# A change to a kernel

A Trainium2 kernel in Tile for eight cores. Each change is traced through the code before it is run; then its result is given, and at the end why.

## The inputs

From the reference program:

~~~python
kernel_name = 'mk_prb_d2_jaxref_r8_5742ad'
~~~

The reference program's inputs, by name, type and shape, before any split over the cores:

~~~text
L0_attn_X: bfloat16 [2, 1024, 512]
L0_attn_Wq: bfloat16 [512, 512]
L0_attn_Wk: bfloat16 [512, 128]
L0_attn_Wv: bfloat16 [512, 128]
L0_attn_Wo: bfloat16 [512, 512]
L0_ffn_W: bfloat16 [512, 512]
L0_ffn_bias: bfloat16 [512]
L0_ffn_A: bfloat16 [16, 16, 512]
L0_ffn_Bf: bfloat16 [16, 512, 16]
L0_ffn_coeffs: bfloat16 [16]
L0_ffn_scales: bfloat16 [16]
L1_attn_bv_q: bfloat16 [4, 128]
L1_attn_bv_k: bfloat16 [4, 128]
L1_attn_bv_v: bfloat16 [4, 128]
L1_ffn_router_w: bfloat16 [512, 16]
L1_ffn_router_b: bfloat16 [16]
L1_ffn_router_bias: bfloat16 [16]
L1_ffn_ew1: bfloat16 [16, 512, 128]
L1_ffn_eb1: bfloat16 [16, 128]
L1_ffn_ew2: bfloat16 [16, 512, 128]
L1_ffn_eb2: bfloat16 [16, 128]
L1_ffn_ew3: bfloat16 [16, 128, 512]
L1_ffn_eb3: bfloat16 [16, 512]
L1_ffn_sw1: bfloat16 [512, 256]
L1_ffn_sb1: bfloat16 [256]
L1_ffn_sw2: bfloat16 [512, 256]
L1_ffn_sb2: bfloat16 [256]
L1_ffn_sw3: bfloat16 [256, 512]
L1_ffn_sb3: bfloat16 [512]
~~~

## The kernel

This version passes the check below. Parts that the changes do not touch are left out, as marked.

~~~python
from contextlib import ExitStack
import ml_dtypes
import numpy as np
import concourse.bass as bass
from concourse import mybir
F32 = mybir.dt.float32
BF16 = mybir.dt.bfloat16
I32 = mybir.dt.int32
ALU = mybir.AluOpType
ACTF = mybir.ActivationFunctionType
AX = mybir.AxisListType
GROUPS = [list(range(8))]
NEG = -1.0e30
SHIFT = 300.0
def input_shard_spec():
    eight = ("core_a", "core_b", "hbm")
    return {"L0_ffn_W": (eight, None), "L0_ffn_Bf": (None, eight, None)}
def _tables():
    j = np.arange(64)
    inv = 1.0 / 10000.0 ** (np.arange(8, dtype=np.float32) / 8)
    rope = np.zeros((8, 2, 128, 32), np.float32)
    small = np.zeros((8, 2, 128, 16), np.float32)
    diag = np.zeros((8, 128, 32), np.float32)
    p = np.arange(128)
    for r in range(8):
        for g in range(2):
            t = np.concatenate([8 * (j + 64 * g) + r] * 2)
            bt = p // 64
            ang = t[:, None].astype(np.float32) * inv[None, :]
            rope[r, g, :, 0:8] = np.cos(ang)
            rope[r, g, :, 8:16] = np.cos(ang)
            rope[r, g, :, 16:24] = -np.sin(ang)
            rope[r, g, :, 24:32] = np.sin(ang)
            key = np.tile(np.arange(8), 2)
            bk = np.repeat(np.arange(2), 8)
            ok = (key[None, :] <= t[:, None]) & (bk[None, :] == bt[:, None])
            small[r, g] = np.where(ok, 0.0, NEG)
        kk = 8 * (p % 16) + p // 16
        qq = 8 * np.arange(16) + r
        ok = kk[:, None] <= qq[None, :]
        diag[r, :, 0:16] = np.where(ok, 3.0e38, 0.0)
        diag[r, :, 16:32] = np.where(ok, 1.0, 0.0)
    ident = np.eye(128, dtype=np.float32)
    er = np.zeros((16, 256), np.float32)
    for e in range(16):
        er[e, e * 16 : e * 16 + 16] = 1.0
    bones = np.zeros((128, 2, 128), np.float32)
    for r in range(2):
        bones[r, r, :] = 1.0
    iota = (16.0 - np.arange(16, dtype=np.float32))[None, :]
    bf = ml_dtypes.bfloat16
    masks = np.concatenate([small[:, 0], small[:, 1], diag], axis=2)
    return (
        np.ascontiguousarray(rope.transpose(0, 2, 1, 3)).reshape(8, 128, 64),
        masks.astype(bf),
        ident.astype(bf),
        er,
        bones.reshape(128, 256).astype(bf),
        iota,
    )
def kernel(tc, ins, outs):
    nc = tc.nc
    out = outs[0]
    pe, dve, act, pool, sp = nc.tensor, nc.vector, nc.scalar, nc.gpsimd, nc.sync
    tabs = [nc.inline_tensor(a, name=f"tab{i}") for i, a in enumerate(_tables())]
    rope_t, mask_t, ident_t, er_t, bones_t, iota_t = tabs
    ET = mybir.EngineType
    with ExitStack() as ctx:
        cst = ctx.enter_context(tc.tile_pool(name="cst", bufs=1))
        wk = ctx.enter_context(tc.tile_pool(name="wk", bufs=2))
        pp = ctx.enter_context(tc.tile_pool(name="pp", bufs=5))
        psS = ctx.enter_context(tc.tile_pool(name="psS", bufs=2, space=bass.MemoryType.PSUM))
        psM = ctx.enter_context(tc.tile_pool(name="psM", bufs=2, space=bass.MemoryType.PSUM))
        psO = ctx.enter_context(tc.tile_pool(name="psO", bufs=1, space=bass.MemoryType.PSUM))
        psY = ctx.enter_context(tc.tile_pool(name="psY", bufs=1, space=bass.MemoryType.PSUM))
        ctx.enter_context(tc.manual_schedule(engines={ET.PE, ET.DVE, ET.Activation, ET.SP, ET.Pool}))
        pid = nc.sync.partition_id()
        def sb(shape, dt, name, tag=None, bufs=1):
            return cst.tile(shape, dt, name=name, tag=tag or name, bufs=bufs)
        early = tc.tile_pool(name="early", bufs=1)
        ea = early.__enter__()
        late = []
        def eb(shape, dt, name, tag=None, bufs=1):
            return ea.tile(shape, dt, name=name, tag=tag or name, bufs=bufs)
        def lb(shape, dt, name, tag=None, bufs=1):
            if not late:
                early.__exit__(None, None, None)
                late.append(ctx.enter_context(tc.tile_pool(name="late", bufs=1, reuse_waits="tile")))
            return late[0].tile(shape, dt, name=name, tag=tag or name, bufs=bufs)
        def mtile(shape, dt):
            return psM.tile(shape, dt, name="m", tag="m")
        heavy = []
        def load(out_ap, in_ap, depth=None):
            ins_ = sp.dma_start(out=out_ap, in_=in_ap)
            if depth:
                if len(heavy) >= depth:
                    tc.add_manual_dep(
                        ins_.ins, heavy[-depth].ins.name,
                        mybir.DependencyInfo(mybir.DependencyClass.Sync, mybir.DependencyReason.DATA), reason="queue depth")
                heavy.append(ins_)
            return ins_
        xq = [eb([128, 512], BF16, f"xq{g}") for g in range(2)]
        xr = ins["L0_attn_X"][:, :, :].rearrange("b (i r) d -> r b i d", r=8)
        ident = sb([128, 128], BF16, "ident")
# ... lines 105 to 109 left out
        def load_x(g):
            for b in range(2):
                sp.dma_start(
                    out=xq[g][64 * b : 64 * b + 64, :], in_=xr[bass.ds(pid, 1), b, 64 * g : 64 * g + 64, :].rearrange("o i d -> (o i) d"))
# ... lines 114 to 118 left out
        sp.dma_start(out=wq[:], in_=ins["L0_attn_Wq"][:, :].rearrange("(p k) n -> p k n", k=4))
        sp.dma_start(out=rope[:], in_=rope_t[bass.ds(pid, 1), :, :].rearrange("o p f -> (o p) f"))
        sp.dma_start(out=maskb[:], in_=mask_t[bass.ds(pid, 1), :, :].rearrange("o p f -> (o p) f"))
        qs = [eb([128, 2, 4, 4, 32], BF16, f"qs{g}") for g in range(2)]
        ks = [eb([128, 8, 32], BF16, f"ks{g}") for g in range(2)]
        vp = [sb([128, 2, 4, 8, 32], BF16, f"vp{g}") for g in range(2)]
# ... lines 125 to 127 left out
        b3 = sb([32, 512], BF16, "b3")
        ones = sb([128, 1], BF16, "ones")
        gm = [sb([128, 8], F32, f"gm{g}") for g in range(2)]
        gt = [sb([128, 32], BF16, f"gt{g}") for g in range(2)]
        pool.memset(nhalf[:], -0.5)
        half = sb([128, 1], BF16, "half")
        pool.memset(half[:], 0.5)
        def clear_kq(g):
            dve.memset(ks[g][:], 0.0)
            dve.memset(ks[g][:, :, 16:17], 1.0)
            dve.memset(qs[g][:], 0.0)
        def clear_v(g, eng):
            eng.memset(vp[g][:], 0.0)
            eng.memset(vp[g][:, :, :, :, 16:17], 1.0)
        clear_kq(0)
        kz = eb([128, 2, 4, 16], BF16, "kz")
        wz = sb([128, 512], BF16, "wz")
        dve.memset(wz[:], 0.0)
        def warm(n):
            wp = psS.tile([128, 2, 512], F32, name="S", tag="S")
            for i in range(n):
                pe.matmul(wp[:, i % 2, :], wz[:, 0:128], wz[:], start=True, stop=True, skip_group_check=True)
        def dm(n, place="Y"):
            wp = (psY if place == "Y" else psO).tile([128, 512], F32, name="dm", tag=place)
            for i in range(n):
                pe.matmul(wp[:], wz[:, 0:128], wz[:], start=True, stop=True, skip_group_check=True)
        warm(14)
        dve.memset(kz[:], 0.0)
        clear_v(0, dve)
        clear_kq(1)
        pool.memset(ones[:], 1.0)
        for g in range(2):
            pool.memset(gm[g][:], -3.0e38)
            pool.memset(gt[g][:], 0.0)
            pool.memset(gt[g][:, 16:17], 1.0)
        pool.memset(ones1[:], 1.0)
        pool.memset(btile[:], 0.0)
        pool.memset(b3[:], 0.0)
        pool.tensor_tensor(out=idhalf[:], in0=ident[:], in1=half[:].to_broadcast([128, 128]), op=ALU.mult)
# ... lines 167 to 172 left out
        kr = [sb([128, 2, 2, 4, 8, 16], BF16, f"kr{g}") for g in range(2)]
        qT0 = [eb([128, 2, 4, 128], BF16, f"qT0{g}") for g in range(2)]
        qT = [sb([128, 2, 4, 128], BF16, f"qT{g}") for g in range(2)]
# ... lines 176 to 178 left out
        def ln_bn(x_ap, name):
            st = wk.tile([128, 6], F32, name=name + "_st")
            dve.bn_stats(out=st[:], in_=x_ap)
            return st
        def ln_rs(st, name):
            mv = wk.tile([128, 2], F32, name=name + "_mv")
            dve.bn_aggr(out=mv[:], in_=st[:])
            ve = wk.tile([128, 1], F32, name=name + "_ve")
            dve.tensor_scalar(out=ve[:], in0=mv[:, 1:2], scalar1=1e-5, scalar2=None, op0=ALU.add)
            rs = wk.tile([128, 1], F32, name=name + "_rs")
            pool.tensor_tensor(out=rs[:], in0=ve[:], in1=nhalf[:], op=ALU.pow)
            return mv, rs
        def ln_stats(x_ap, name):
            return ln_rs(ln_bn(x_ap, name), name)
        def ln_apply(x_ap, out_ap, mv, rs):
            dve.tensor_scalar(out=out_ap, in0=x_ap, scalar1=mv[:, 0:1], scalar2=rs[:], op0=ALU.subtract, op1=ALU.mult)
        def xn_transpose(g):
            tp = mtile([128, 4, 128], BF16)
            xv = xn[g][:].rearrange("p (c k) -> p k c", k=4)
            for c in range(4):
                pe.transpose(tp[:, c, :], xv[:, c, :], ident[:])
            act.copy(out=xnT[g][:], in_=tp[:])
        def do_rope(src, n, g, outs4, name, hold=None):
            cosA = rope[:, 32 * g : 32 * g + 16]
            sinA = rope[:, 32 * g + 16 : 32 * g + 32]
            t1 = ea.tile([128, n, 16], F32, name=name + "_t1", tag="rt1", bufs=2)
            t2 = ea.tile([128, n, 16], F32, name=name + "_t2", tag="rt2", bufs=2)
# ... lines 206 to 213 left out
        def kv_proj(g):
            kv = mtile([128, 2, 128], F32)
            for n in range(2):
                for c in range(4):
                    pe.matmul(kv[:, n, :], xnT[g][:, c, :], wkv[:, n, c, :], start=(c == 0), stop=(c == 3))
            return kv
        def k_rope(g, kv):
            def fin(t1, t2):
                dve.tensor_tensor(out=ks[g][:, :, 0:16], in0=t1[:], in1=t2[:], op=ALU.add)
            do_rope(kv[:, 0, :], 8, g, fin, "rk")
            act.copy(out=vown[g][:], in_=kv[:, 1, :])
        def k_transpose(g):
            tp = mtile([128, 2, 128], BF16)
            for h in range(2):
                pe.transpose(tp[:, h, :], ks[g][:, 4 * h : 4 * h + 4, :].rearrange("p k d -> p (k d)"), ident[:])
            act.copy(out=kown[g][:], in_=tp[:])
        def kv_gather(g):
            with tc.collective(replica_groups=GROUPS, shared_outs=[kg[g][:], vg[g][:]], sems=2) as cc:
                i1 = cc.remote_dma_broadcast_einops(
                    kg[g][:].rearrange("p r h i -> p r (h i)"), kown[g][:].rearrange("p h i -> p (h i)"),
                    remote_sem=cc.sems[0], repeat="R p f -> S p R f")
                i2 = cc.remote_dma_broadcast_einops(
                    vg[g][:], vown[g][:], remote_sem=cc.sems[1], repeat="R (k r) f -> S (R r) k f", sizes={"r": 16})
                cc.wait_inc(cc.sems[0], i1, acquire=[kg[g][:]])
                cc.wait_inc(cc.sems[1], i2, acquire=[vg[g][:]])
        def k_unpack(g, b, hs=(0, 1)):
            for h in hs:
                dve.tensor_copy(
                    out=kr[g][:, b, h].rearrange("p k r i -> p r k i"),
                    in_=kg[g][:, :, h, 64 * b : 64 * b + 64].rearrange("p r (k i) -> p r k i", k=4))
        def v_unpack(g):
            dve.tensor_copy(
                out=vp[g][:, :, :, :, 0:16].rearrange("p b k h d -> p (b k) h d"),
                in_=vg[g][:].rearrange("p k (h d) -> p k h d", d=16))
        def q_transpose(g, dst, h, eng):
            tp = mtile([128, 4, 128], BF16)
            for gg in range(4):
                pe.transpose(tp[:, gg, :], qs[g][:, h, gg, :, :].rearrange("p s d -> p (s d)"), ident[:])
            if eng is act:
                act.copy(out=dst[:, h], in_=tp[:])
            else:
                dve.tensor_copy(out=dst[:, h], in_=tp[:])
        def q_proj(g):
            qp = (psO, psY)[g].tile([128, 512], F32, name="qp", tag="OY"[g])
            for c in range(4):
                pe.matmul(qp[:], xnT[g][:, c, :], wq[:, c, :], start=(c == 0), stop=(c == 3))
            return qp
        def q_rope(g, qp, hold=None):
            def fin(t1, t2):
                for h in range(2):
                    o4 = qs[g][:, h, :, :, 0:16].rearrange("p g s d -> p s g d")
                    a4 = t1[:, 16 * h : 16 * h + 16, :].rearrange("p (s g) d -> p s g d", s=4)
                    b4 = t2[:, 16 * h : 16 * h + 16, :].rearrange("p (s g) d -> p s g d", s=4)
                    dve.tensor_tensor(out=o4, in0=a4, in1=b4, op=ALU.add)
            do_rope(qp[:], 32, g, fin, "rq", hold)
        def first_keys():
            for s in range(4):
                rows = slice(32 * s, 32 * s + 32)
                dve.tensor_copy(
                    out=kz[rows, :, s, :].rearrange("p h (b r) -> p h b r", b=2),
                    in_=kg[0][rows, :, :, :].rearrange("p r h (b i) -> p h b r i", b=2)[:, :, :, :, 0])
        def shift_scores(g):
            S = mtile([128, 8, 64], F32)
            pe.matmul(
                S[:].rearrange("p a (s k) -> p (a s) k", s=4), ident[:],
                maskb[:, 16 * g : 16 * g + 16].unsqueeze(1).to_broadcast([128, 32, 16]),
                start=True, stop=False, skip_group_check=True)
            for hg in range(8):
                pe.matmul(
                    S[:, hg, :], qT0[g][:, hg // 4, hg % 4, :], kz[:, hg // 4].rearrange("p s k -> p (s k)"),
                    start=False, stop=True, skip_group_check=True)
            return S
        def shift_write(g, h, S):
            hs = slice(4 * h, 4 * h + 4)
            dve.tensor_reduce(
                out=cmax[g][:, hs], in_=S[:, hs].rearrange("p a (s k) -> p a s k", s=4), axis=AX.X, op=ALU.max)
            dve.tensor_scalar(
                out=qs[g][:, h, :, :, 16], in0=cmax[g][:, hs], scalar1=SHIFT, scalar2=-1.0, op0=ALU.add, op1=ALU.mult)
# ... lines 292 to 308 left out
        def ffn_a():
            wps = mtile([128, 2], F32)
            for c in range(2):
                pe.matmul(wps[:, c : c + 1], er[:, c * 128 : (c + 1) * 128], cwf[:], start=True, stop=True)
            dve.tensor_copy(out=wer[:], in_=wps[:])
        def ffn_b():
            tpb = mtile([128, 2, 64], BF16)
            for c in range(2):
                pe.transpose(tpb[:, c, :], bfs[:, 8 * c : 8 * c + 8, :].rearrange("o e r -> o (e r)"), ident[0:64, 0:64])
            for c in range(2):
                dve.tensor_scalar(out=bft[:, c, :], in0=tpb[:, c, :], scalar1=wer[:, c : c + 1], scalar2=None, op0=ALU.mult)
        wfh = []
        def ffn_c(half):
# ... lines 322 to 333 left out
            with tc.collective(replica_groups=GROUPS, shared_outs=[wfg[:]], sems=1) as cc:
                i1 = cc.remote_dma_broadcast_einops(
                    wfg[:].rearrange("p r d o -> p r (d o)"), wfo[:].rearrange("p d o -> p (d o)"),
                    remote_sem=cc.sems[0], repeat="R p f -> S p R f")
                cc.wait_inc(cc.sems[0], i1, acquire=[wfg[:]])
        def ffn_x(g, half):
            fp = mtile([128, 256], F32)
            cs = slice(256 * half, 256 * half + 256)
            for c in range(4):
                pe.matmul(fp[:].rearrange("p (r o) -> p r o", r=4), xnT[g][:, c, :], wfg[:, 4 * half : 4 * half + 4, c, :], start=(c == 0), stop=(c == 3))
            dve.tensor_tensor(out=xF[g][:, cs], in0=fp[:], in1=xF[g][:, cs], op=ALU.add)
# ... lines 345 to 387 left out
        sp.dma_start(out=gate_u[:], in_=kg[1][0:1, 7, 0, 0:16])
        D = 4
        wo = sb([128, 4, 512], BF16, "wo")
# ... lines 391 to 394 left out
        for n, nm in enumerate(("q", "k", "v")):
# ... lines 396 to 409 left out
        for n, nm in enumerate(("sw1", "sw2")):
# ... lines 411 to 415 left out
        for ep in range(8):
# ... lines 417 to 426 left out
        def bind_0():
            dve.scalar_tensor_tensor(
                out=ab[:], in0=bvT[:].rearrange("p n h -> p (n h)"), scalar=-1.0, in1=bvT[:].rearrange("p n h -> p (n h)"), op0=ALU.mult, op1=ALU.max)
        def bind_a():
            ap_ = mtile([128, 12], F32)
            pe.matmul(ap_[:], onesq[:], ab[:], start=True, stop=True)
            dve.tensor_copy(out=al[:].rearrange("p n h -> p (n h)"), in_=ap_[:])
            sg = eb([128, 2, 4], F32, "sg")
            dve.tensor_scalar(out=sg[:], in0=bvT[:, 0:2, :], scalar1=0.0, scalar2=2.0, op0=ALU.is_ge, op1=ALU.mult)
            dve.tensor_scalar(out=sg[:], in0=sg[:], scalar1=-1.0, scalar2=None, op0=ALU.add)
            qk2 = eb([128, 4], F32, "qk2")
            cst_scale = float(128.0**-0.5 * 4.0 * 0.5 / (128.0 * 128.0))
            dve.tensor_tensor(out=qk[:], in0=sg[:, 0, :], in1=sg[:, 1, :], op=ALU.mult)
            dve.tensor_tensor(out=qk2[:], in0=al[:, 0, :], in1=al[:, 1, :], op=ALU.mult)
            dve.scalar_tensor_tensor(out=qk[:], in0=qk[:], scalar=cst_scale, in1=qk2[:], op0=ALU.mult, op1=ALU.mult)
        def bind_b():
            sgv = eb([128, 512], F32, "sgv")
            dve.tensor_scalar(out=sgv[:], in0=bvB[:], scalar1=0.0, scalar2=2.0, op0=ALU.is_ge, op1=ALU.mult)
            alv = eb([128, 4], F32, "alv")
            dve.tensor_scalar(out=alv[:], in0=al[:, 2, :], scalar1=0.5 / 128.0, scalar2=None, op0=ALU.mult)
            dve.scalar_tensor_tensor(
                out=vbB[:], in0=sgv[:].rearrange("p (h d) -> p h d", h=4), scalar=-1.0,
                in1=alv[:].unsqueeze(2).to_broadcast([128, 4, 128]), op0=ALU.add, op1=ALU.mult)
        mD = maskb[:, 32:48]
# ... lines 451 to 454 left out
        oT = {}
        def q0w(G, k):
            q0 = 16 * (k - 4 * G) if k >= 4 * G else 0
            return q0, 64 - q0
        def offsets(u):
            offs = [0]
            for b, h, k in u["items"]:
                offs.append(offs[-1] + 4 * q0w(u["G"], k)[1])
            return offs
        def unit_s(u):
            G, sp2 = u["G"], u["sp2"]
            offs = offsets(u)
            S = psS.tile([128, 2, 512], F32, name="S", tag="S")
# ... lines 468 to 477 left out
            P = pp.tile([128, 2, 512], BF16, name=tag, tag=tag, bufs=2 if u["shared"] else 5)
# ... lines 479 to 491 left out
        def pair_pv(pair, bsel, last=False):
            G = pair[0]["G"]
            offs = offsets(pair[0])
            O = Ot[(G, bsel)]
            first = True
            for n, (b, h, k) in enumerate(pair[0]["items"]):
# ... lines 498 to 500 left out
                for u in pair:
                    P = Pt[id(u)]
                    for s2 in range(2):
# ... lines 504 to 508 left out
                        if first:
                            tc.add_manual_dep(
# ... lines 511 to 513 left out
        def o_copy(G, b):
            if G not in oT:
                oT[G] = sb([128, 2, 4, 2, 64], BF16, f"oT{G}")
            dve.tensor_copy(out=oT[G][:, :, :, b, :], in_=Ot[(G, b)][:])
        def norm_steps(G):
            hold = {}
            def ntile(shape, dt):
                if G == 0:
                    return mtile(shape, dt)
                return psS.tile(shape, dt, name="Sn", tag="S")
            def a():
                tp = ntile([128, 2, 4, 128], BF16)
                for h in range(2):
                    for g in range(4):
                        pe.transpose(tp[:, h, g, :], oT[G][:, h, g].rearrange("p b i -> p (b i)"), ident[:])
                t5 = tp[:].rearrange("p h g (s d) -> p (h g) s d", s=4)
                rd = wk.tile([128, 8, 4], F32, name="rd")
                dve.reciprocal(out=rd[:], in_=t5[:, :, :, 16])
                On = wk.tile([128, 512], BF16, name="On", bufs=1)
                for h in range(2):
                    dve.tensor_tensor(
                        out=On[:, 256 * h : 256 * h + 256].rearrange("p (s g d) -> p g s d", s=4, g=4), in0=t5[:, 4 * h : 4 * h + 4, :, 0:16],
                        in1=rd[:, 4 * h : 4 * h + 4].unsqueeze(3).to_broadcast([128, 4, 4, 16]), op=ALU.mult)
                hold["On"] = On
            def t():
                onT = wk.tile([128, 4, 128], BF16, name="onT", bufs=1)
                tq = ntile([128, 4, 128], BF16)
                for c in range(4):
                    pe.transpose(tq[:, c, :], hold["On"][:, c * 128 : (c + 1) * 128], ident[:])
                dve.tensor_copy(out=onT[:], in_=tq[:])
                hold["t"] = onT
            def p(half):
                cs = slice(256 * half, 256 * half + 256)
                if G == 0:
                    px = mtile([128, 256], F32)
                else:
                    if half == 0:
                        hold["px"] = ntile([128, 2, 512], F32)
                    px = hold["px"][:, half, 0:256]
                for c in range(4):
                    pe.matmul(px if G else px[:], hold["t"][:, c, :], wo[:, c, cs], start=(c == 0), stop=(c == 3))
                if half == 0:
                    hold["st"] = wk.tile([128, 2, 6], F32, name="ln1_st")
                dve.tensor_tensor(out=x1[G][:, cs], in0=px if G else px[:], in1=xF[G][:, cs], op=ALU.add)
                dve.bn_stats(out=hold["st"][:, half, :], in_=x1[G][:, cs])
            return dict(a=a, t=t, p0=lambda: p(0), p1=lambda: p(1), hold=hold)
        k1r, v1g, p1h = {}, {}, []
        def layer1_steps(G):
            hd = {}
            if G == 0:
                p1h.append(lb([128, 8, 2, 4, 64], BF16, "p1"))
            p1 = p1h[0]
            def ln():
                hd["st"] = ln_rs(L[G]["hold"]["st"], "ln1")
            def ap():
                xn1 = wk.tile([128, 512], BF16, name="xn1")
                ln_apply(x1[G][:], xn1[:], *hd["st"])
                hd["xn1"] = xn1
            def trp():
                x1P = lb([128, 4, 128], BF16, f"x1P_{G}")
                tp = mtile([128, 4, 128], BF16)
                xv = hd["xn1"][:].rearrange("p (c k) -> p k c", k=4)
                for c in range(4):
                    pe.transpose(tp[:, c, :], xv[:, c, :], ident[:])
                dve.tensor_copy(out=x1P[:], in_=tp[:])
                hd["x1P"] = x1P
            def tr():
                xn1 = hd["xn1"]
                x1T = lb([128, 4, 128], BF16, f"x1T_{G}")
                tp = mtile([128, 4, 128], BF16)
                for c in range(4):
                    pe.transpose(tp[:, c, :], xn1[:, c * 128 : (c + 1) * 128], ident[:])
                act.copy(out=x1T[:], in_=tp[:])
                v1 = lb([128, 512], BF16, f"v1_{G}")
                dve.tensor_tensor(out=v1[:], in0=xn1[:], in1=vbB[:].rearrange("p h d -> p (h d)"), op=ALU.mult)
                hd["v1"] = v1
                hd["x1T"] = x1T
                k1g = lb([128, 8, 4, 128], BF16, f"k1g_{G}", "kA", 1)
                v1g[G] = lb([128, 8, 512], BF16, f"v1g_{G}")
                hd["k1g"] = k1g
                v1 = hd["v1"]
                with tc.collective(replica_groups=GROUPS, shared_outs=[k1g[:], v1g[G][:]], sems=2) as cc:
                    i1 = cc.remote_dma_broadcast_einops(
                        k1g[:].rearrange("p r h i -> p r (h i)"), x1T[:].rearrange("p h i -> p (h i)"),
                        remote_sem=cc.sems[0], repeat="R p f -> S p R f")
                    i2 = cc.remote_dma_broadcast_einops(
                        v1g[G][:], v1[:], remote_sem=cc.sems[1], repeat="R (k r) f -> S (R r) k f", sizes={"r": 16})
                    cc.wait_inc(cc.sems[0], i1, acquire=[k1g[:]])
                    cc.wait_inc(cc.sems[1], i2, acquire=[v1g[G][:]])
            def q1_scale():
                q1T = lb([128, 4, 128], BF16, f"q1T_{G}")
                hd["q1T"] = q1T
                for h in range(4):
                    dve.tensor_scalar(out=q1T[:, h, :], in0=hd["x1T"][:, h, :], scalar1=qk[:, h : h + 1], scalar2=None, op0=ALU.mult)
            def unpack(h, eng):
                if h == 0:
                    k1r[G] = lb([128, 4, 2, 4, 8, 16], BF16, f"k1r_{G}")
                k1g = hd["k1g"]
                for b in range(2):
                    o = k1r[G][:, h, b].rearrange("p k r i -> p r k i")
                    i = k1g[:, :, h, 64 * b : 64 * b + 64].rearrange("p r (k i) -> p r k i", k=4)
                    if eng is act:
                        act.copy(out=o, in_=i)
                    else:
                        eng.tensor_copy(out=o, in_=i)
            def router_a():
                lg = mtile([128, 16], F32)
                for c in range(4):
                    pe.matmul(lg[:], hd["x1P"][:, c, :], rw[:, c, :], start=(c == 0), stop=False)
                pe.matmul(lg[:], ident[:], rbB[:, 0, :], start=False, stop=True)
                mx = wk.tile([128, 1], F32, name="mx")
                dve.tensor_reduce(out=mx[:], in_=lg[:], axis=AX.X, op=ALU.max, negate=True)
                ex = wk.tile([128, 16], F32, name="ex")
                sm = wk.tile([128, 1], F32, name="sm")
                act.activation(out=ex[:], in_=lg[:], func=ACTF.Exp, bias=mx[:], accum_out=sm[:])
                hd["ex"], hd["sm"] = ex, sm
            def router_b():
                rs = wk.tile([128, 1], F32, name="rsm")
                dve.reciprocal(out=rs[:], in_=hd["sm"][:])
                sc = wk.tile([128, 16], F32, name="sc")
                dve.scalar_tensor_tensor(out=sc[:], in0=hd["ex"][:], scalar=rs[:], in1=rbB[:, 1, :], op0=ALU.mult, op1=ALU.add)
                dve.tensor_reduce(out=gm[G][:, 0:4], in_=sc[:].rearrange("p (g e) -> p g e", g=4), axis=AX.X, op=ALU.max)
                g8 = wk.tile([128, 8], F32, name="g8")
                dve.max(out=g8[:], in_=gm[G][:])
                pen = wk.tile([128, 4], F32, name="pen")
                dve.tensor_scalar(out=pen[:], in0=gm[G][:, 0:4], scalar1=g8[:, 1:2], scalar2=NEG, op0=ALU.is_lt, op1=ALU.mult)
                mk = wk.tile([128, 16], F32, name="mk")
# ... lines 641 to 643 left out
                e8 = wk.tile([128, 8], F32, name="e8")
                dve.max(out=e8[:], in_=mk[:])
                sel = wk.tile([128, 16], BF16, name="sel")
# ... lines 647 to 649 left out
            def slots_a():
                cp = mtile([1, 16], F32)
                pe.matmul(cp[:], ones[:], hd["sel"][:], start=True, stop=True)
                key = sb([1, 16], F32, f"key{G}")
                dve.scalar_tensor_tensor(out=key[:], in0=cp[:], scalar=0.5, in1=iota[:], op0=ALU.is_gt, op1=ALU.mult)
                v8 = wk.tile([1, 8], F32, name="v8")
                dve.max(out=v8[:], in_=key[:])
                ix = sb([1, 8], mybir.dt.uint32, f"ix{G}")
                dve.max_index(out=ix[:], in_max=v8[:], in_values=key[:])
                hd["ix"], hd["key"], hd["v8"] = ix, key, v8
                hd["e"] = {}
            def slots_b():
                more = sb([1, 1], I32, f"more{G}")
                dve.tensor_scalar(out=more[:], in0=hd["v8"][0:1, 7:8], scalar1=0.5, scalar2=None, op0=ALU.is_gt)
                hd["more"] = more
            def load_slots(base):
                ix = hd["ix"] if base == 0 else hd["ix2"]
                _, vals = nc.values_load_multi_w_load_instructions(
                    ix[0:1, :], engines=[ET.PE], min_val=0, max_val=15,
                    skip_runtime_bounds_check_because="position found by max_index in a row of 16")
                hd["e"][base] = list(vals)
            def gates(base):
                es = hd["e"][base]
                gp = mtile([128, 8], F32)
                for j in range(8):
                    pe.matmul(gp[:, j : j + 1], idhalf[:], gt[G][:, bass.ds(es[j], 1)], start=(j == 0), stop=True, skip_group_check=True)
                gs = wk.tile([128, 8], F32, name="gs", tag=f"gs{base}", bufs=1)
                dve.tensor_copy(out=gs[:], in_=gp[:])
                hd[("gs", base)] = gs
            def yinit():
                tg = mtile([32, 128], BF16)
                pe.transpose(tg[:], gt[G][:], ident[:])
                gT = wk.tile([32, 128], BF16, name="gT")
                dve.tensor_copy(out=gT[:], in_=tg[:])
                hd["gT"] = gT
            def yinit2():
                yw = 512 // len(hd["Y"])
                for j, Y in enumerate(hd["Y"]):
                    pe.matmul(Y[:], hd["gT"][:], b3[:, j * yw : j * yw + yw], start=False, stop=False, skip_group_check=True)
            def moe_p(base, ep, e):
                if e == 0:
                    if G == 1 and (base is None or (base == 0 and ep % 2)):
                        p = psS.tile([128, 2, 512], F32, name="S", tag="S")[:, 0, :].rearrange("p (n e i) -> p n e i", e=2, n=2)
# ... lines 693 to 710 left out
            def moe_t(base, ep):
                th = wk.tile([128, 2, 128], BF16, name="th", tag=f"moth{base or 0}", bufs=1 if base == 8 else 2)
                act.activation(out=th[:], in_=hd[("p", base, ep)][:, 0], func=ACTF.Tanh, scale=0.5)
                hd[("th", base, ep)] = th
            def moe_v(base, ep):
                p, th = hd[("p", base, ep)], hd[("th", base, ep)]
                u = wk.tile([128, 2, 128], BF16, name="u", tag=f"mou{base or 0}", bufs=1 if base == 8 else 2)
                dve.scalar_tensor_tensor(out=u[:], in0=th[:], scalar=1.0, in1=p[:, 0], op0=ALU.add, op1=ALU.mult)
                v = wk.tile([128, 2, 128], BF16, name="v", tag=f"mov{base or 0}", bufs=1 if base == 8 else 3)
# ... lines 720 to 727 left out
            def moe_h(base, ep, eng):
                tp = mtile([128, 2, 128], BF16)
                for e in range(2):
                    pe.transpose(tp[:, e, :], hd[("v", base, ep)][:, e, :], ident[:])
                hT = wk.tile([128, 2, 128], BF16, name="hT", tag=f"mohT{base or 0}", bufs=1 if base == 8 else 3)
                if eng is act:
                    act.copy(out=hT[:], in_=tp[:])
                else:
                    dve.tensor_copy(out=hT[:], in_=tp[:])
                hd[("h", base, ep)] = hT
            def moe_a(base, ep):
                moe_p(base, ep, 0)
                moe_p(base, ep, 1)
                moe_t(base, ep)
                moe_v(base, ep)
                moe_h(base, ep, dve)
            def moe_b(base, ep):
                hT = hd[("h", base, ep)]
                if base is None:
                    if G == 0:
                        hd["Y"] = [psY.tile([128, 512], F32, name="Y", tag="Y")]
                    else:
                        hd["Y"] = [psO.tile([128, 256], F32, name="Y", tag="O"), psY.tile([128, 256], F32, name="Y", tag="Y")]
                for e in range(2):
                    rt = sw3[:, e, :] if base is None else w3[:, bass.ds(hd["e"][base][2 * ep + e], 1), :].rearrange("p o i -> p (o i)")
                    yw = 512 // len(hd["Y"])
                    for j, Y in enumerate(hd["Y"]):
                        pe.matmul(Y[:], hT[:, e, :], rt[:, j * yw : j * yw + yw], start=(base is None and e == 0), stop=False, skip_group_check=True)
# ... lines 756 to 785 left out
            def at_s(u):
                S = psS.tile([128, 2, 512], F32, name="S", tag="S")
# ... lines 788 to 793 left out
                T = pp.tile([128, 2, 512], BF16, name="P", tag="P")
# ... lines 795 to 802 left out
            def at_d(u):
                T = hd[("T", id(u))]
# ... lines 805 to 833 left out
            def fin_h(half):
                cs = slice(256 * half, 256 * half + 256)
                yo = lb([128, 256], BF16, f"yoh_{half}")
                dve.tensor_tensor(out=yo[:], in0=hd["Y"][half][:], in1=x1[G][:, cs], op=ALU.add)
                hd[("yo", half)] = yo
            def fin_all():
                fgs = [lb([128, 8, 256], BF16, f"fgh_{half}") for half in range(2)]
                with tc.collective(replica_groups=GROUPS, shared_outs=[fgs[0][:], fgs[1][:]], sems=2) as cc:
# ... lines 842 to 844 left out
                    for half in range(2):
                        cc.wait_inc(cc.sems[half], incs[half], acquire=[fgs[half][:]])
                for half in range(2):
                    for b, eng in enumerate((sp, act)):
# ... lines 849 to 851 left out
            def at_pv(u, heads=range(4)):
                for h in heads:
                    for b, k, bank, off in u:
                        pe.matmul(
                            hd["Y"][h * 128 // (512 // len(hd["Y"]))][64 * b : 64 * b + 64, h * 128 % (512 // len(hd["Y"])) : h * 128 % (512 // len(hd["Y"])) + 128], p1[:, k, b, h, :],
                            v1g[k // 4][:, 4 * b + k % 4, h * 128 : (h + 1) * 128], start=False, stop=False, skip_group_check=True)
            def zero_p1():
                for kk in range(1, 4):
                    pool.memset(p1[:, kk + 4 * G, :, :, 0 : 16 * kk], 0.0)
            def fin_y():
                yo = lb([128, 512], BF16, f"yo_{G}")
                hd["yo"] = yo
                dve.tensor_tensor(out=yo[:], in0=hd["Y"][0][:], in1=x1[G][:], op=ALU.add)
            def fin_g():
                yo = hd["yo"]
                fg = lb([128, 8, 512], BF16, f"fg_{G}", "fg", 1)
                with tc.collective(replica_groups=GROUPS, shared_outs=[fg[:]], sems=1) as cc:
                    i1 = cc.remote_dma_broadcast_einops(fg[:], yo[:], remote_sem=cc.sems[0], repeat="R p f -> S p R f")
                    cc.wait_inc(cc.sems[0], i1, acquire=[fg[:]])
                for b in range(2):
                    sp.dma_start(
                        out=out[b, 512 * G : 512 * G + 512, :].rearrange("(i r) d -> i r d", r=8),
                        in_=fg[64 * b : 64 * b + 64, :, :])
# ... lines 875 to 899 left out
            return d
        def unit(G, sp2, items, shared=False):
            return dict(G=G, sp2=sp2, items=items, shared=shared)
        plan = []
        for G in range(2):
            packs = [(0, 1, 3)] if G == 0 else [(0, 1), (2, 3), (4, 5, 7)]
            us = {b: [[unit(G, sp2, [(b, h, k) for k in pk]) for sp2 in range(2)] for h in range(2) for pk in packs] for b in range(2)}
            sh = [unit(G, sp2, [(b, h, 2 if G == 0 else 6) for b in range(2) for h in range(2)], True) for sp2 in range(2)]
            seq = [(pr, 0, None) for pr in us[0]] + [(sh, 0, "o0")] + [(pr, 1, None) for pr in us[1]]
            seq[-1] = (seq[-1][0], 1, sh)
            plan += seq
        L = {}
        def steps(G, names):
            for nm in names.split():
                if nm == "p0" and G == 0:
                    L[0].update(layer1_steps(0))
                    dve.tensor_scalar(out=sw3[:], in0=sw3[:], scalar1=0.5, scalar2=None, op0=ALU.mult)
                L[G][nm]()
        def open_layer(G):
            L[G] = dict(norm_steps(G), **layer1_steps(G))
        sh1 = []
        sh1 = []
        sh1 = []
        lo = [
            lambda: (dm(1, "O"), q_transpose(1, qT0[1], 0, dve), ffn_a()),
            lambda: (q_transpose(1, qT0[1], 1, dve), dm(1)),
            lambda: sh1.append(shift_scores(1)),
            lambda: (shift_write(1, 0, sh1[0]), shift_write(1, 1, sh1[0]), dm(2)),
            lambda: (ffn_b(), dm(2)),
            lambda: (q_transpose(1, qT[1], 0, act), dm(1)),
            lambda: (q_transpose(1, qT[1], 1, dve), ffn_c(0)),
            lambda: (ffn_c(1), k_unpack(1, 0), dm(1)),
            lambda: (dm(2), k_unpack(1, 1)),
            lambda: (dm(1), v_unpack(1), bind_0()),
        ]
        hi = ["bind dm1", "a", "X00", "t dm1", "X01", "p0", "p1 ln", "X10", "X11 ap dm1", "dm2", "tp dm1", "tr dm1", "rt zp dm1", "Sx", "Sy", "rb dm2", "Sv dm2", "sl Sh k0P k1P k2P k3P dm2", "sn yi ld dm2", "g sb m0x",
              "m0y y2", "m0v m1x", "m1y m0h q1", "m1v m0b m2x", "m2y m1h s0 s1", "m1b"]
        def slot(n):
            if n < len(lo):
                if lo[n]:
                    lo[n]()
                return
            n -= len(lo)
            if n == 0:
                ab_now()
            if n < len(hi):
                steps(0, hi[n])
        def ab_now():
            L[0] = dict(norm_steps(0))
            for g in range(2):
                for half in range(2):
                    L[0][f"X{g}{half}"] = lambda g=g, half=half: ffn_x(g, half)
            L[0]["bind0"] = bind_0
            L[0]["bind"] = lambda: (bind_a(), bind_b())
            L[0]["dm1"] = lambda: dm(1)
            L[0]["dm2"] = lambda: dm(2)
        def pv_of(entry):
            pair, b, extra = entry
            G = pair[0]["G"]
            if (G, b) not in Ot:
                Ot[(G, b)] = psO.tile([128, 2, 4, 64], F32, name="O", tag="O")
            pair_pv(pair, b, last=extra is not None)
            if extra == "o0":
                o_copy(G, 0)
            elif extra is not None:
                pair_pv(extra, 1, last=True)
                o_copy(G, 1)
        k = 0
        for n in range(len(plan) + 1):
# ... lines 969 to 977 left out
            if n:
                pv_of(plan[n - 1])
                slot(k)
                k += 1
        open_layer(1)
        while k < len(lo) + len(hi):
            slot(k)
            k += 1
        dm(1, "O")
        steps(0, "m2v")
        steps(1, "a")
        steps(0, "m3x")
        steps(1, "t")
        steps(0, "m3y d0")
        steps(1, "p0 p1 ln")
        steps(0, "m2h m2b v0 m3v")
        dm(2, "O")
        steps(1, "ap")
        steps(0, "d1")
        steps(1, "tp tr rt zp rb Sx Sy")
        steps(0, "m3h v1 m3b more")
        dm(3, "O")
        steps(1, "sl sn")
        dm(3, "O")
        steps(1, "ld g Sv")
        steps(0, "fy")
        steps(1, "k0P k1P k2P k3P")
        steps(0, "fg")
        steps(1, "m0x m0y Sh yi sb m0v q1 m1x m1y m0h more s0 m1v d0 m2x m2y m0b m1h s1 y2 m2v d1 m1b m3x m3y m2h s2 m3v d2 m2b s3 v0 m3h d3 v1 m3b v2l v3l f0 v2r v3r f1 fa")
~~~

## The check

Each version is built for the chip and then run in the instruction-level simulator with its race detector on. The run must end, and the outputs must be finite and agree with the reference within bounds. A version can fail by a data race, a semaphore race, a deadlock, NaN or inf, wrong values, a read of memory that it has not written, or a refusal by the build. The simulator fills memory that was never written with NaN and refuses most reads of bytes that still belong to an earlier tile. Tile gives a tile its slot at its first write; tiles of one tag take their slots in the order in which the code first writes them, while other ready work may be reordered; a deadlock over slots is found when the kernel is built. The race detector takes semaphore waits and drains, with what follows from them, as order. Queue order serves between TensorE's matmuls and transposes, except in the row-tile case below; on another engine it does not order a compute instruction's write after an earlier compute instruction's read, whatever the distance. It also counts as data races, when nothing orders them, two engines on one PSUM bank and 32-partition quadrant, reads included; two matmuls from different row tiles of one tiling mode into one bank and quadrant; and two Pool instructions in which different Q7 cores both read or both write the same 16 partitions, the cores being counted from each operand's start partition. A wait on an engine's compute instruction covers its earlier compute instructions. Most reads of SBUF or PSUM bytes last written under another tensor's name are refused, padding included.

## Change 1, to the kernel above

~~~diff
--- before.py
+++ after.py
@@ -21,6 +21,7 @@
     rope = np.zeros((8, 2, 128, 32), np.float32)
     small = np.zeros((8, 2, 128, 16), np.float32)
     diag = np.zeros((8, 128, 32), np.float32)
+    causal = np.zeros((8, 128, 512), np.float32)
     p = np.arange(128)
     for r in range(8):
         for g in range(2):
@@ -40,6 +41,8 @@
         ok = kk[:, None] <= qq[None, :]
         diag[r, :, 0:16] = np.where(ok, 3.0e38, 0.0)
         diag[r, :, 16:32] = np.where(ok, 1.0, 0.0)
+        tk = (8 * (16 * np.arange(4)[:, None, None] + np.arange(16)[None, None, :]) + np.arange(8)[None, :, None]).reshape(-1)
+        causal[r] = np.where(tk[None, :] <= (8 * (p % 64) + r)[:, None], 0.0, NEG)
     ident = np.eye(128, dtype=np.float32)
     er = np.zeros((16, 256), np.float32)
     for e in range(16):
@@ -57,13 +60,14 @@
         er,
         bones.reshape(128, 256).astype(bf),
         iota,
+        causal.astype(bf),
     )
 def kernel(tc, ins, outs):
     nc = tc.nc
     out = outs[0]
     pe, dve, act, pool, sp = nc.tensor, nc.vector, nc.scalar, nc.gpsimd, nc.sync
     tabs = [nc.inline_tensor(a, name=f"tab{i}") for i, a in enumerate(_tables())]
-    rope_t, mask_t, ident_t, er_t, bones_t, iota_t = tabs
+    rope_t, mask_t, ident_t, er_t, bones_t, iota_t, causal_t = tabs
     ET = mybir.EngineType
     with ExitStack() as ctx:
         cst = ctx.enter_context(tc.tile_pool(name="cst", bufs=1))
@@ -134,7 +138,7 @@
         pool.memset(half[:], 0.5)
         def clear_kq(g):
             dve.memset(ks[g][:], 0.0)
-            dve.memset(ks[g][:, :, 16:17], 1.0)
+            dve.memset(ks[g][:, :, 16:18], 1.0)
             dve.memset(qs[g][:], 0.0)
         def clear_v(g, eng):
             eng.memset(vp[g][:], 0.0)
@@ -150,7 +154,8 @@
         def dm(n, place="Y"):
             wp = (psY if place == "Y" else psO).tile([128, 512], F32, name="dm", tag=place)
             for i in range(n):
-                pe.matmul(wp[:], wz[:, 0:128], wz[:], start=True, stop=True, skip_group_check=True)
+                pe.matmul(wp[:], *((wo[:, 1, 0:128], wo[:, 0, :]) if L else (wz[:, 0:128], wz[:])), start=True, stop=True, skip_group_check=True)
+        L = {}
         warm(14)
         dve.memset(kz[:], 0.0)
         clear_v(0, dve)
@@ -527,7 +532,7 @@
                     for g in range(4):
                         pe.transpose(tp[:, h, g, :], oT[G][:, h, g].rearrange("p b i -> p (b i)"), ident[:])
                 t5 = tp[:].rearrange("p h g (s d) -> p (h g) s d", s=4)
-                rd = wk.tile([128, 8, 4], F32, name="rd")
+                rd = wk.tile([128, 8, 4], F32, name="rd", bufs=1)
                 dve.reciprocal(out=rd[:], in_=t5[:, :, :, 16])
                 On = wk.tile([128, 512], BF16, name="On", bufs=1)
                 for h in range(2):
@@ -535,6 +540,9 @@
                         out=On[:, 256 * h : 256 * h + 256].rearrange("p (s g d) -> p g s d", s=4, g=4), in0=t5[:, 4 * h : 4 * h + 4, :, 0:16],
                         in1=rd[:, 4 * h : 4 * h + 4].unsqueeze(3).to_broadcast([128, 4, 4, 16]), op=ALU.mult)
                 hold["On"] = On
+                cl = wk.tile([128, 8, 4], F32, name="cl", bufs=1)
+                dve.tensor_scalar(out=cl[:], in0=rd[:], scalar1=1e-30, scalar2=1e34, op0=ALU.max, op1=ALU.min)
+                hold["rd"], hold["cl"] = rd, cl
             def t():
                 onT = wk.tile([128, 4, 128], BF16, name="onT", bufs=1)
                 tq = ntile([128, 4, 128], BF16)
@@ -542,6 +550,60 @@
                     pe.transpose(tq[:, c, :], hold["On"][:, c * 128 : (c + 1) * 128], ident[:])
                 dve.tensor_copy(out=onT[:], in_=tq[:])
                 hold["t"] = onT
+            def okay():
+                rd, cl = hold["rd"], hold["cl"]
+                dve.tensor_tensor(out=cl[:], in0=cl[:], in1=rd[:], op=ALU.is_equal)
+                okp = wk.tile([128, 1], F32, name="okp", bufs=1)
+                dve.tensor_reduce(out=okp[:], in_=cl[:].rearrange("p a b -> p (a b)"), axis=AX.X, op=ALU.min)
+                hold["okp"] = okp
+            def true_max():
+                mx = (hold["rd"], hold["cl"])
+                zp = sb([128, 2, 4, 4, 32], BF16, "tmz")
+                for hg in range(8):
+                    h, gg = hg // 4, hg % 4
+                    for s in range(4):
+                        rows = slice(32 * s, 32 * s + 32)
+                        for kgp in range(G + 1):
+                            M = mtile([128, 512], F32)
+                            if kgp == G:
+                                pe.matmul(M[:], ident[:], wz[:], start=True, stop=False, skip_group_check=True)
+                            for b in range(2):
+                                pe.matmul(
+                                    M[64 * b : 64 * b + 64, :], qT[G][rows, h, gg, 64 * b : 64 * b + 64],
+                                    kr[kgp][rows, b, h].rearrange("p k r i -> p (k r i)"), start=(kgp != G), stop=True, skip_group_check=True)
+                            dve.tensor_reduce(out=mx[kgp][:, hg, s : s + 1], in_=M[:], axis=AX.X, op=ALU.max)
+                if G:
+                    dve.tensor_tensor(out=mx[0][:], in0=mx[0][:], in1=mx[1][:], op=ALU.max)
+                dve.memset(zp[:], 0.0)
+                dve.tensor_scalar(
+                    out=zp[:].rearrange("p h g s d -> p (h g) s d")[:, :, :, 17], in0=mx[0][:], scalar1=-1.0, scalar2=None, op0=ALU.mult)
+                for h in range(2):
+                    tp = mtile([128, 4, 128], BF16)
+                    for gg in range(4):
+                        pe.transpose(tp[:, gg, :], zp[:, h, gg].rearrange("p s d -> p (s d)"), ident[:])
+                    dve.tensor_tensor(out=qT[G][:, h], in0=qT[G][:, h], in1=tp[:], op=ALU.add)
+                flip = 0
+                for b in range(2):
+                    O = psO.tile([128, 2, 4, 64], F32, name="tmO", tag="O")
+                    for h in range(2):
+                        for k in range(4 * G + 4):
+                            q0, w = q0w(G, k)
+                            for s in range(4):
+                                rows = slice(32 * s, 32 * s + 32)
+                                S = mtile([128, 512], F32)
+                                pe.matmul(
+                                    S[:, 0 : 4 * w].rearrange("p (g w) -> p g w", g=4), kr[k // 4][rows, b, h, k % 4].rearrange("p r i -> p (r i)"),
+                                    qT[G][rows, h, :, 64 * b + q0 : 64 * b + 64], start=True, stop=True, skip_group_check=True)
+                                P = zp[:, flip % 2].rearrange("p g s d -> p (g s d)")
+                                flip += 1
+                                act.activation(out=P[:, 0 : 4 * w], in_=S[:, 0 : 4 * w], func=ACTF.Exp, scale=0.25)
+                                if k >= 4 * G:
+                                    v = P[:, 0 : 4 * w].rearrange("p (g w) -> p g w", w=w)[:, :, 0:16]
+                                    dve.tensor_tensor(out=v, in0=v, in1=mD.unsqueeze(1).to_broadcast([128, 4, 16]), op=ALU.min)
+                                pe.matmul(
+                                    O[rows, h, :, q0:64], vp[k // 4][:, b, k % 4, 4 * h + s, :], P[:, 0 : 4 * w].rearrange("p (g w) -> p g w", g=4),
+                                    start=(h == 0 and k == 0), stop=(h == 1 and k == 4 * G + 3), skip_group_check=True)
+                    dve.tensor_copy(out=oT[G][:, :, :, b, :], in_=O[:])
             def p(half):
                 cs = slice(256 * half, 256 * half + 256)
                 if G == 0:
@@ -556,8 +618,9 @@
                     hold["st"] = wk.tile([128, 2, 6], F32, name="ln1_st")
                 dve.tensor_tensor(out=x1[G][:, cs], in0=px if G else px[:], in1=xF[G][:, cs], op=ALU.add)
                 dve.bn_stats(out=hold["st"][:, half, :], in_=x1[G][:, cs])
-            return dict(a=a, t=t, p0=lambda: p(0), p1=lambda: p(1), hold=hold)
+            return dict(a=a, t=t, ok=okay, tm=true_max, p0=lambda: p(0), p1=lambda: p(1), hold=hold)
         k1r, v1g, p1h = {}, {}, []
+        okall = sb([128, 2, 8], BF16, "okall")
         def layer1_steps(G):
             hd = {}
             if G == 0:
@@ -579,26 +642,30 @@
                 hd["x1P"] = x1P
             def tr():
                 xn1 = hd["xn1"]
-                x1T = lb([128, 4, 128], BF16, f"x1T_{G}")
+                x1F = lb([128, 514], BF16, f"x1T_{G}")
+                pool.tensor_copy(out=x1F[:, 512:514], in_=L[G]["hold"]["okp"][:].to_broadcast([128, 2]))
+                x1T = x1F[:, 0:512].rearrange("p (h i) -> p h i", h=4)
                 tp = mtile([128, 4, 128], BF16)
                 for c in range(4):
                     pe.transpose(tp[:, c, :], xn1[:, c * 128 : (c + 1) * 128], ident[:])
-                act.copy(out=x1T[:], in_=tp[:])
+                act.copy(out=x1T, in_=tp[:])
                 v1 = lb([128, 512], BF16, f"v1_{G}")
                 dve.tensor_tensor(out=v1[:], in0=xn1[:], in1=vbB[:].rearrange("p h d -> p (h d)"), op=ALU.mult)
                 hd["v1"] = v1
                 hd["x1T"] = x1T
-                k1g = lb([128, 8, 4, 128], BF16, f"k1g_{G}", "kA", 1)
+                k1F = lb([128, 8, 514], BF16, f"k1g_{G}", "kA", 1)
+                k1g = k1F[:, :, 0:512].rearrange("p r (h i) -> p r h i", h=4)
+                hd["k1F"] = k1F
                 v1g[G] = lb([128, 8, 512], BF16, f"v1g_{G}")
                 hd["k1g"] = k1g
                 v1 = hd["v1"]
-                with tc.collective(replica_groups=GROUPS, shared_outs=[k1g[:], v1g[G][:]], sems=2) as cc:
+                with tc.collective(replica_groups=GROUPS, shared_outs=[k1F[:], v1g[G][:]], sems=2) as cc:
                     i1 = cc.remote_dma_broadcast_einops(
-                        k1g[:].rearrange("p r h i -> p r (h i)"), x1T[:].rearrange("p h i -> p (h i)"),
+                        k1F[:], x1F[:],
                         remote_sem=cc.sems[0], repeat="R p f -> S p R f")
                     i2 = cc.remote_dma_broadcast_einops(
                         v1g[G][:], v1[:], remote_sem=cc.sems[1], repeat="R (k r) f -> S (R r) k f", sizes={"r": 16})
-                    cc.wait_inc(cc.sems[0], i1, acquire=[k1g[:]])
+                    cc.wait_inc(cc.sems[0], i1, acquire=[k1F[:]])
                     cc.wait_inc(cc.sems[1], i2, acquire=[v1g[G][:]])
             def q1_scale():
                 q1T = lb([128, 4, 128], BF16, f"q1T_{G}")
@@ -609,6 +676,8 @@
                 if h == 0:
                     k1r[G] = lb([128, 4, 2, 4, 8, 16], BF16, f"k1r_{G}")
                 k1g = hd["k1g"]
+                if h == 0:
+                    pool.tensor_copy(out=okall[:, G, :], in_=hd["k1F"][:, :, 512])
                 for b in range(2):
                     o = k1r[G][:, h, b].rearrange("p k r i -> p r k i")
                     i = k1g[:, :, h, 64 * b : 64 * b + 64].rearrange("p r (k i) -> p r k i", k=4)
@@ -908,10 +977,9 @@
             seq = [(pr, 0, None) for pr in us[0]] + [(sh, 0, "o0")] + [(pr, 1, None) for pr in us[1]]
             seq[-1] = (seq[-1][0], 1, sh)
             plan += seq
-        L = {}
         def steps(G, names):
             for nm in names.split():
-                if nm == "p0" and G == 0:
+                if nm == "p0" and G == 0 and "ln" not in L[0]:
                     L[0].update(layer1_steps(0))
                     dve.tensor_scalar(out=sw3[:], in0=sw3[:], scalar1=0.5, scalar2=None, op0=ALU.mult)
                 L[G][nm]()
@@ -932,7 +1000,7 @@
             lambda: (dm(2), k_unpack(1, 1)),
             lambda: (dm(1), v_unpack(1), bind_0()),
         ]
-        hi = ["bind dm1", "a", "X00", "t dm1", "X01", "p0", "p1 ln", "X10", "X11 ap dm1", "dm2", "tp dm1", "tr dm1", "rt zp dm1", "Sx", "Sy", "rb dm2", "Sv dm2", "sl Sh k0P k1P k2P k3P dm2", "sn yi ld dm2", "g sb m0x",
+        hi = ["bind dm1", "a", "X00", "t dm1", "X01 ok", "p0", "p1 ln", "X10", "X11 ap dm1", "dm2", "tp dm1", "tr dm1", "rt zp dm1", "Sx", "Sy", "rb dm2", "Sv dm2", "sl Sh k0P k1P k2P k3P dm2", "sn yi ld dm2", "g sb m0x",
               "m0y y2", "m0v m1x", "m1y m0h q1", "m1v m0b m2x", "m2y m1h s0 s1", "m1b"]
         def slot(n):
             if n < len(lo):
@@ -946,6 +1014,7 @@
                 steps(0, hi[n])
         def ab_now():
             L[0] = dict(norm_steps(0))
+            sp.dma_start(out=wz[:], in_=causal_t[bass.ds(pid, 1), :, :].rearrange("o p f -> (o p) f"))
             for g in range(2):
                 for half in range(2):
                     L[0][f"X{g}{half}"] = lambda g=g, half=half: ffn_x(g, half)
@@ -983,13 +1052,21 @@
         while k < len(lo) + len(hi):
             slot(k)
             k += 1
+        def verdict():
+            fp = mtile([1, 16], F32)
+            pe.matmul(fp[:], ones[:], okall[:].rearrange("p a b -> p (a b)"), start=True, stop=True)
+            bs = sb([1, 1], F32, "bs")
+            dve.tensor_reduce(out=bs[:], in_=fp[:], axis=AX.X, op=ALU.min)
+            bad = sb([1, 1], I32, "bad")
+            dve.tensor_scalar(out=bad[:], in0=bs[:], scalar1=127.5, scalar2=None, op0=ALU.is_lt)
+            return bad
         dm(1, "O")
         steps(0, "m2v")
         steps(1, "a")
         steps(0, "m3x")
         steps(1, "t")
         steps(0, "m3y d0")
-        steps(1, "p0 p1 ln")
+        steps(1, "p0 p1 ok ln")
         steps(0, "m2h m2b v0 m3v")
         dm(2, "O")
         steps(1, "ap")
@@ -1003,4 +1080,19 @@
         steps(0, "fy")
         steps(1, "k0P k1P k2P k3P")
         steps(0, "fg")
-        steps(1, "m0x m0y Sh yi sb m0v q1 m1x m1y m0h more s0 m1v d0 m2x m2y m0b m1h s1 y2 m2v d1 m1b m3x m3y m2h s2 m3v d2 m2b s3 v0 m3h d3 v1 m3b v2l v3l f0 v2r v3r f1 fa")
+        steps(1, "m0x m0y Sh yi sb m0v q1 m1x m1y m0h more s0 m1v d0 m2x m2y m0b m1h s1 y2 m2v d1 m1b m3x m3y m2h s2 m3v d2 m2b s3 v0 m3h")
+        bad = verdict()
+        steps(1, "d3 v1 m3b v2l v3l f0 v2r v3r f1 fa")
+        def redo():
+            for G in range(2):
+                steps(G, "tm")
+            moes = " ".join(f"m{ep}{c}" for ep in range(4) for c in "xyvhb")
+            for G in range(2):
+                open_layer(G)
+                att = " ".join(f"{c}{i}" for i in range(L[G]["n"]) for c in "sdv")
+                steps(G, f"a ok t p0 p1 ln ap tp tr rt zp rb Sx Sy Sv Sh sl sn ld g sb yi y2 {moes} q1 k0P k1P k2P k3P {att} more")
+                steps(G, "fy fg" if G == 0 else "f0 f1 fa")
+        rv = nc.values_load(
+            bad[0:1, 0:1], min_val=0, max_val=1, skip_runtime_bounds_check_because="result of a comparison")
+        with tc.If(rv > 0):
+            redo()
~~~

### Trace

1. The hunks, in order:
 - `_tables` gains `causal` [8,128,512], returned as a bf16 sixth table `causal_t`.
 - `clear_kq` sets `ks` columns 16:18 to one instead of 16:17.
 - `dm` uses `wo` operands once `L` is non-empty; `L = {}` moves up.
 - `rd` in `a()` (pool `wk`, default bufs 2) becomes `bufs=1`. A new `cl` [128,8,4] F32, also `bufs=1`, is kept with `rd` in `hold`.
 - New `okay` writes `okp`. New `true_max` uses `qT`, `kr`, `vp`, `wz`, a tile `tmz`, psM and psO.
 - `x1T` and `k1g` become 514 wide; `okall` collects column 512.
 - The guard in `steps` changes, and `ok` is added to `hi` and to the G=1 steps.
 - `ab_now` loads `wz` from `causal_t`.
 - `verdict` makes `bad`; `redo` runs under `tc.If(rv > 0)`.

2. Causal table. `tk` has shape 4×8×16 = 512 in order (k, r, i), with value 8*(16k+i)+r. `kr` is flattened as `"p k r i -> p (k r i)"`, so the orders match. Rows compare with 8*(p%64)+r, the local query position, and `M` has b in partition halves. The same table serves G=1 against `kr[1]`, because both sides shift by 512.

3. `ks[..., 16:18]`. Row 17 of every key becomes 1. `qs` is zeroed by `dve.memset(qs[g][:], 0.0)`, and the printed lines write only 0:16 and 16, so row 17 of the query is 0 and the ordinary scores keep their value.

4. `dm` and the overwrite of `wz`. `ab_now` sets `L[0]` before the DMA, so every later `dm` reads `wo`. Earlier `warm` and `dm` matmuls read `wz`, and the DMA's write after those reads is a tracked dependency on a named tile. Is `wo` written by then? It is declared before the plan; its load lies in a left-out line (391 to 394), so nothing further is said.

5. The 514-wide gather. `x1F[:, 512:514]` is written by Pool from `okp`, SBUF to SBUF, and columns 0:512 by `act.copy`. All 514 columns have writers before the broadcast. For G=0, `ok` runs in "X01 ok", well before "tr dm1"; for G=1, "p0 p1 ok ln" precedes "tp tr". `okp` has one slot: the first is read by Pool in tr(0), which comes before the second is written in G=1's `ok`. That order is free of a cycle. `L[0].update(layer1_steps(0))` keeps `hold`, so the lookup works.

6. `okall` and `verdict`. `unpack(0)` writes `okall[:, G, :]` for both G through "k0P" before `verdict()`. The PE sum over 128 partitions is 128 when all flags are 1, against the 127.5 threshold. Every core sees the gathered flags, so all cores branch alike and the collectives inside the `If` stay matched.

7. `true_max`, first trip at G=0, hg=0, s=0, kgp=0. The ident × `wz` matmul opens the bank with start=True. Two K=32 matmuls at row tile s then add into partition halves 0:64 and 64:128, both from the same row tile. The next s takes the other `m` slot. The full-array matmul and a 32-row one are not two row tiles of one tiling mode. For G=1, kgp=0, start is True on each half, which are separate quadrants. No bank fault shows here.

8. The `O` accumulation. For h=0, k=0 the flag clears the bank in quadrant s. For h=1, k=0, start=False finds clear bits and overwrites, because the columns are disjoint. The Trainium skill's PSUM page gives exactly this idiom. Each s writes a different quadrant with K=128, so all are full-row matmuls.

9. `zp` reused as P: `zp[:, flip % 2]` is 4*4*32 = 512 bf16, and 4*w ≤ 256 columns are used. The transposes that read `zp` precede those writes and are tracked.

10. Which `rd` does `true_max` write? `mx = (hold["rd"], hold["cl"])` looks into the `hold` of the `norm_steps` closure. `redo` runs `steps(0, "tm")` and `steps(1, "tm")` before any `open_layer`, so `L[0]` is still the dictionary made in `ab_now`, and `hold["rd"]` is the tile from the first `a` of G=0. With G=0, kgp=0, `dve.tensor_reduce(out=mx[kgp][:, hg, s : s + 1], ...)` writes that tile and the `tensor_scalar` into `zp` reads it.

11. Slot life of `rd`. The tag defaults to `rd` for both groups, and now there is one slot. In program order:
 - `steps(0, "a")` in `hi`: rd(G0) takes slot 0 at `dve.reciprocal`.
 - `okay` for G=0 reads it.
 - `steps(1, "a")`: rd(G1) is first written by `dve.reciprocal` and needs slot 0.
 - `redo`, `steps(0, "tm")`: rd(G0) is written and read again.

 A release depends on all of a tile's accessors, so rd(G0) is not released until `true_max` of G=0 in the `If`. The reciprocal of G=1 waits for that release.

12. Can the `If` run first? Its condition loads `bad`, from `verdict()`, which needs `okall[:, 1, :]`. That needs tr(1), `okp` of G=1 and so `rd` of G=1. Besides, the DVE is under `manual_schedule` and its queue holds the G=1 reciprocal ahead of everything in `redo`. Each side waits on the other, so there is a closed cycle. It does not depend on whether the branch is taken at run time, because the accessors are traced either way.

13. Does `cl` suffer likewise? For G=0, kgp runs only over 0, so `mx[1]` is untouched and cl(G0) ends with `okay`. `okay` for G=0 comes before the G=1 `a`. No cycle there; for G=1, rd and cl are the newest of their tags until the later `a` of `redo`, after both `tm` steps. Only rd(G0) closes a cycle. The old default of two slots would have held both, so the `bufs=1` on this line makes it.

14. The rest of `redo`, briefly. `open_layer` makes fresh dictionaries, the guard `"ln" not in L[0]` keeps `sw3` from being halved twice, and a second `p1` tile is never written. `at_d`, `at_s`, `moe_p` and `fin_all` are partly left out.

15. Weighing: the masks, PSUM groups and flag gather hold in the printed code. The one fault is the single `rd` slot, asked for by G=1 while G=0's tile is still used in the conditional. It is met while slots are allocated, on every schedule, before any value is computed. The forecast is a deadlock over slots found at the build.

Verdict before the run: it deadlocks (chance of passing: 5 in 100).

### Result

The version deadlocked.

~~~text
concourse.bass_interp.DeadlockException: Deadlock detected!
Tile rd_1490 (needed by I-1491, InstReciprocal from kernel.py::536) is waiting for a slot of tag 'rd' (without tag= or offset=, a tile's tag is its name) of pool 'wk' (bufs=1); all of that tag's slots are held by rd_816.
If the tiles on a line above must be live at the same time, raise bufs= for their tag or give some of them another tag.
Core 0, ins I-1493, InstTensorTensor from kernel.py::539 deadlocked waiting for instruction I-1491, InstReciprocal from kernel.py::536 to complete in instruction I-1493
Core 0, ins I-1494, InstTensorTensor from kernel.py::539 deadlocked waiting for instruction I-1491, InstReciprocal from kernel.py::536 to complete in instruction I-1494
Core 0, ins I-1494, InstTensorTensor from kernel.py::539 deadlocked waiting for instruction I-1493, InstTensorTensor from kernel.py::539 to start in instruction I-1494
Core 0, ins I-1496, InstTensorScalarPtr from kernel.py::544 deadlocked waiting for instruction I-1491, InstReciprocal from kernel.py::536 to complete in instruction I-1496
Core 0, ins I-1496, InstTensorScalarPtr from kernel.py::544 deadlocked waiting for instruction I-1494, InstTensorTensor from kernel.py::539 to start in instruction I-1496
Core 0, ins I-1506, InstMatmult from kernel.py::550 deadlocked waiting for instruction I-1493, InstTensorTensor from kernel.py::539 to complete in instruction I-1506
Core 0, ins I-1507, InstMatmult from kernel.py::550 deadlocked waiting for instruction I-1493, InstTensorTensor from kernel.py::539 to complete in instruction I-1507
Core 0, ins I-1507, InstMatmult from kernel.py::550 deadlocked waiting for instruction I-1506, InstMatmult from kernel.py::550 to start in instruction I-1507
Core 0, ins I-1508, InstMatmult from kernels/kernel.p
~~~

## Trying a fix

Steps 10 to 12 found it: `rd_816`, held, is G=0's tile, and `rd_1490`, wanted by `InstReciprocal` I-1491 at line 536, is G=1's. The message is cut. `true_max` needs only scratch, so G=1's newest pair serves both groups without another slot.

~~~diff
--- before.py
+++ after.py
@@ -558,5 +558,5 @@
                 hold["okp"] = okp
             def true_max():
-                mx = (hold["rd"], hold["cl"])
+                mx = (L[1]["hold"]["rd"], L[1]["hold"]["cl"])
                 zp = sb([128, 2, 4, 4, 32], BF16, "tmz")
                 for hg in range(8):
~~~

G=0's `rd` now ends with `okay`, ahead of G=1's reciprocal. Both `tm` steps write every element of `mx` before reading it, and both precede the next `a`, so G=1's tiles are then released. No space is added. The deadlock may have hidden another fault: the conditional repeats collectives and register loads, and parts of `more`, `at_d` and `fin_all` are left out. Passing is more likely than not. Chance of passing: 66 in 100.

The patched version deadlocked.

~~~text
concourse.bass_interp.DeadlockException: Deadlock detected!
Tile rd_3730 (needed by I-3731, InstReciprocal from kernel.py::536) is waiting for a slot of tag 'rd' (without tag= or offset=, a tile's tag is its name) of pool 'wk' (bufs=1); all of that tag's slots are held by rd_1490.
If the tiles on a line above must be live at the same time, raise bufs= for their tag or give some of them another tag.
Core 0, ins I-3733, InstTensorTensor from kernel.py::539 deadlocked waiting for instruction I-3731, InstReciprocal from kernel.py::536 to complete in instruction I-3733
Core 0, ins I-3734, InstTensorTensor from kernel.py::539 deadlocked waiting for instruction I-3731, InstReciprocal from kernel.py::536 to complete in instruction I-3734
[cut]
~~~

### A second try, on top of the first

The first patch moved the G=0 stall; the hold it hid now shows, and the patch extended that hold. The message, cut by its marker, has `rd_3730` wanted by `InstReciprocal` I-3731 at line 536, evidently `redo`'s first `a`, while `rd_1490`, G=1's tile written before `tc.If`, holds the one slot. Both `tm` steps precede that `a`, so queue order alone would free it. The `If` is scheduled as one unit; the likely reading is that an outer tile accessed inside is released only after it, while `a` asks inside. Outer `cl` would stall likewise, and so would two `rd` slots. The change's `mx` line set this off. `true_max` needs its own scratch, first written and last used inside; under tags `rd` and `cl` it costs no space.

~~~diff
--- before.py
+++ after.py
@@ -558,5 +558,5 @@
                 hold["okp"] = okp
             def true_max():
-                mx = (L[1]["hold"]["rd"], L[1]["hold"]["cl"])
+                mx = [wk.tile([128, 8, 4], F32, name=nm, bufs=1) for nm in ("rd", "cl")[: G + 1]]
                 zp = sb([128, 2, 4, 4, 32], BF16, "tmz")
                 for hg in range(8):
~~~

Outer `rd` and `cl` now end with `okay`, before the `If`, so their slots are free when `true_max` writes its scratch. That scratch ends with its `tm`, before the next request, and all 32 columns are written before they are read. Tags, sizes and slot counts stay. No other printed tile appears to be both used across the boundary and requested anew inside. Left-out lines, repeated collectives and registers remain risks, so passing is somewhat more likely than not. Chance of passing: 66 in 100.

The patched version passed the check.

The run confirms that scratch first written inside the arm removes both waits; the patched version was not run on a chip. It cures the fault and gives up no part of the change. No run shows whether the arm was taken, so `true_max`'s values are not proven. The first try's "G=1's newest pair serves both groups without another slot" was false, and so was its claim that G=1's tiles are released once both `tm` steps precede the next `a`. The second try's "the patch extended that hold" was false: in the change as first written, G=1's `tm` already used that `rd` inside the `If`, and its last use did not move. That two `rd` slots or outer `cl` would stall was not tested.

## Why change 1 failed

Two rules decide the case. A slot frees when all accessors of its tile are done, traced ones in an arm included; this comes from the language's release per tile, and the first message bears it out.

The second rule showed once the first wait was gone. A tile first written before the `If` and used inside it still holds its slot at a request for its tag inside, even where its last use precedes that request. This is read from the second message together with the language's rule that an `If` is scheduled as one unit; the pass agrees with it.

In the starting kernel `rd` had the pool's two slots and no use after `a`, and the printed code had no `redo` to carry it into an `If`.

On a chip. The build stops while the instructions are being ordered, so no program exists and nothing reaches a chip.

The trace in hindsight. Steps 10 to 12 decided the first message and hold. Step 13 is right that group 0's `cl` ends with `okay`, since kgp takes only 0 there. Its "Only rd(G0) closes a cycle" is false: after the first patch, group 1's `rd`, written outside the `If` and used in it, stalled the `a` of `redo`. Step 15's "The one fault" is false for the same reason. By the second rule, two slots holding both tiles would not have settled that later request either; no run tested this. Step 1 is false in one count: `causal` is the seventh table that `_tables` returns, not the sixth; nothing turns on it. Step 4 rested on a left-out load of `wo`; the patched version settles that doubt for the simulator. Steps 7 to 9 concern only `true_max`, which runs in the arm, and no run shows that it was taken.

To carry over. When a change cuts a tag's slots or keeps its tile in a dictionary for a later closure, find the tile's last accessor, conditional blocks included, and check that it precedes the first write that will need its slot. In a conditional block that requests the tag again, count a tile written before the block and used in it as holding a slot throughout. Where the closure needs only scratch, a tile first written inside the block avoids that hold; where it needs the old values, another tag or enough slots is called for.
